# A change to a kernel

A Trainium2 kernel in raw Bass. Each change is traced through the code before it is run; then its result is given, and at the end why.

## The inputs

From the reference program:

~~~python
kernel_name = 'mk_metaformer_d1_conv_nhwc256_391ef7'
~~~

The reference program's inputs, by name, type and shape:

~~~text
x: float32 [4, 64, 64, 256]
L0_ffn_W_gat: float32 [256, 16]
L0_ffn_att_src: float32 [4, 4]
L0_ffn_att_dst: float32 [4, 4]
L0_ffn_b_gat: float32 [16]
L0_ffn_ln_gamma: float32 [16]
L0_ffn_ln_beta: float32 [16]
L0_ffn_W1: float32 [4, 256, 512]
L0_ffn_b1: float32 [4, 512]
L0_ffn_W2: float32 [4, 512, 256]
L0_ffn_b2: float32 [4, 256]
L0_ffn_edge_index: int32 [2, 1048576]
~~~

## The kernel

This version passes the check below. Parts that the changes do not touch are left out, as marked.

~~~python
import numpy as np
import concourse.bass as bass
from concourse import mybir
F32 = mybir.dt.float32
BF16 = mybir.dt.bfloat16
I32 = mybir.dt.int32
ALU = mybir.AluOpType
ACT = mybir.ActivationFunctionType
AX = mybir.AxisListType
P = 128
IMAGES, SIDE, D = 4, 64, 256
M = SIDE * SIDE
TOKENS = IMAGES * M
TILES = TOKENS // P
PAIRS = TILES // 2
PAIRS_OF_IMAGE = M // P // 2
DC = D // P
BANK = 512
CORR_CHUNKS = M // BANK
EXPERTS, HEADS, HID = 4, 4, 512
HC = HID // P
GAT = HEADS * EXPERTS
TAB = HEADS + GAT + HEADS
LN_C_EPS, LN_T_EPS, LN_G_EPS = 1e-6, 1e-5, 1e-5
EDGES = 1048576
ECOLS = EDGES // P
ECHUNK = 512
EQ = 4
CHUNK = EQ * P
MAX_CHUNKS = EDGES // CHUNK + TILES
CHUNK_COLS = (MAX_CHUNKS + 8 + P - 1) // P
# ... lines 32 to 35 left out
MASKED = -1.0e30
SUPER = P
GROUPS = SUPER // 4
# ... lines 39 to 46 stand in the diff
C_BEFORE = C_WINDOW + 2 * P - 1
C_PICK = C_BEFORE + 3 * GROUPS
C_LIFT = C_PICK + GROUPS
C_ALL = C_LIFT + 1
C_NET = C_ALL
WIRES = P
# ... lines 53 to 67 left out
    for at in range(0, WIRES, 2 * p):
# ... lines 69 to 74 left out
TICKS = len(GROUP_STAGES) + 1
# ... lines 76 to 95 left out
def shape_constants():
    c = np.zeros((P, C_TOTAL), np.float32)
    r = np.arange(P)
# ... lines 99 to 105 stand in the diff
    c[:, C_BEFORE:C_BEFORE + 3 * GROUPS] = r[:, None] < 4 * (np.arange(3 * GROUPS) % GROUPS)[None, :]
    g = r[:3 * GROUPS]
# ... lines 108 to 145 left out
class Tally:
    def __init__(self, engine, sem, base=0):
        self.engine, self.sem, self.base, self.n = engine, sem, base, 0
    def mark(self, instruction):
        self.n += 1
        return instruction.then_inc(self.sem, 1)
    def wait(self):
        self.engine.wait_ge(self.sem, self.base + self.n)
    def then(self, instruction):
        self.mark(instruction)
        self.wait()
class Buffers:
    pass
def build(nc, x, w_gat, att_src, att_dst, b_gat, ln_gamma, ln_beta, w1, b1, w2, b2, edges, consts, out):
    sb = nc.alloc_sbuf_tensor
    sem = nc.alloc_semaphore
    def scratch(name, shape, dt=F32):
        return nc.dram_tensor(name, shape, dt, kind="Internal").ap()
    settled = [sem(f"settled_{e}") for e in ("vector", "gpsimd", "sync", "tensor")]
    xnt_d = scratch("xnt_d", [P, DC, TOKENS])
    hk_d = scratch("hk_d", [P, DC, TOKENS])
    x2_d = scratch("x2_d", [TILES, P, D])
    y_d = scratch("y_d", [TILES, P, EXPERTS * D])
    table_d = scratch("table_d", [TOKENS, TAB])
# ... lines 170 to 172 left out
    chunk_tile_d = scratch("chunk_tile_d", [CHUNK_COLS, P], I32)
    loops_d = scratch("loops_d", [1, 2], I32)
# ... lines 175 to 184 stand in the diff
    cst = sb("cst", [P, C_ALL], F32)
    net = sb("net", [P, TICKS, WIRES], F32)
# ... lines 187 to 193 stand in the diff
    psum = nc.alloc_psum_tensor("psum", [P, 8, BANK], F32)
    ident = cst[:, C_IDENT:C_IDENT + P]
    ones = cst[:, C_ONES:C_ONES + P]
    iota = cst[:, C_IOTA:C_IOTA + P]
    def carve(first, shape, dt=F32):
        n = int(np.prod(shape))
        width = n if dt in (F32, I32) else n // 2
        v = arena[:, first:first + width]
        if dt is not F32:
            v = v.bitcast(dt)
        if len(shape) == 2:
            return v.rearrange("p (a b) -> p a b", a=shape[0])
        if len(shape) == 3:
            return v.rearrange("p (a b c) -> p a b c", a=shape[0], b=shape[1])
        return v
    b = Buffers()
    b.arena, b.att_dst, b.att_src, b.b1, b.b1s, b.b2 = (
        arena, att_dst, att_src, b1, b1s, b2)
    b.b2s, b.b_gat, b.carve, b.chunk_tile_d, b.consts, b.counts = (
        b2s, b_gat, carve, chunk_tile_d, consts, counts)
    b.cst, b.edges, b.eps, b.gat, b.gathered_d, b.ident = (
        cst, edges, eps, gat, gathered_d, ident)
    b.iota, b.iota_bf, b.ln_beta, b.ln_gamma, b.loops_d, b.ones = (
        iota, iota_bf, ln_beta, ln_gamma, loops_d, ones)
    b.ones_bf, b.order_bf, b.out_t, b.place_d, b.psum, b.rank_bf = (
        ones_bf, order_bf, out_t, place_d, psum, rank_bf)
    b.sb, b.sem, b.settled, b.sorted_d, b.table_d, b.w1 = (
        sb, sem, settled, sorted_d, table_d, w1)
    b.w1s, b.w2, b.w2s, b.w_gat, b.words_d, b.wtab = (
# ... lines 223 to 229 stand in the diff
    segment_max(nc, b)
# ... lines 231 to 233 left out
def prepare(nc, b):
    sem, carve, psum = b.sem, b.carve, b.psum
    const_in, weight_in = sem("const_in"), sem("weight_in")
    consts_cast = sem("consts_cast")
# ... lines 238 to 243 left out
    xt_out = [sem(f"xt_out{s}") for s in range(2)]
# ... lines 245 to 252 stand in the diff
    hi4 = carve(at + 3072, [ECHUNK], I32)
# ... lines 254 to 259 stand in the diff
    xn = [carve(at + 8704 + 1024 * s, [4, D]) for s in range(2)]
    xt = [b.xnt[:, :, s * 512:s * 512 + 512] for s in range(2)]
# ... lines 262 to 277 left out
    with nc.Block() as block:
        @block.sync
        def _(sp):
            sp.dma_start(b.cst[:], b.consts[:, 0:C_ALL]).then_inc(const_in, 16)
            sp.dma_start(b.net[:].rearrange("p t w -> p (t w)"), b.consts[:, C_NET:]).then_inc(const_in, 16)
            for n, v in enumerate((b.att_src.rearrange("h e -> (h e)"), b.att_dst.rearrange("h e -> (h e)"), b.b_gat,
                                   b.ln_gamma, b.ln_beta)):
                sp.dma_start(b.gat[:, n, :], v.rearrange("(o k) -> o k", o=1).broadcast_to([P, GAT])).then_inc(
# ... lines 286 to 288 left out
            with sp.Fori(0, N_E) as i:
                for s in range(2):
                    sp.wait_ge(edges_read, (i * 2 + s) if s == 0 else i * 2)
                    col = (i * 2 + s) * ECHUNK
# ... lines 293 to 300 stand in the diff
            for s in range(2):
                sp.dma_start(xs[s], x_q[s]).then_inc(x_in[s], 16)
            with sp.Fori(0, N_X) as i:
                for s in range(2):
                    sp.wait_ge(turned_copied, i * 2 + s + 1)
                    tok = (i * 2 + s) * 512
                    sp.dma_start(b.xnt_d[:, :, bass.ds(tok, 512)], xt[s]).then_inc(xt_out[s], 16)
                    sp.dma_start(b.hk_d[:, :, bass.ds(tok, 512)], ht[s]).then_inc(xt_out[s], 16)
# ... lines 309 to 315 stand in the diff
                sp.wait_ge(x_in[s], 16 * (N_X + 1))
        @block.vector
        def _(dve):
            t = Tally(dve, dve_step)
            nc.vector.memset(b.eps[:, 0:1], LN_C_EPS)
            nc.vector.memset(b.eps[:, 1:2], LN_T_EPS)
# ... lines 322 to 340 stand in the diff
                    t = Tally(dve, dve_step, base=k * STEPS + base)
# ... lines 342 to 354 stand in the diff
                        cols = slice(u * 64, u * 64 + 64)
                        nc.vector.tensor_tensor(hot16[h], hi4[:, cols].unsqueeze(2).broadcast_to([P, 64, 16]),
                                                b.iota[:, 0:16].unsqueeze(1).broadcast_to([P, 64, 16]), ALU.is_equal)
                        nc.vector.tensor_tensor(hot8[h], lo3[:, cols].unsqueeze(2).broadcast_to([P, 64, 8]),
                                                     b.iota[:, 0:8].unsqueeze(1).broadcast_to([P, 64, 8]),
                                                     ALU.is_equal).then_inc(hot_ready, 1)
                    dve.wait_ge(hot_used, (k + 1) * SUBS)
                    dve.wait_ge(edges_read, k)
                    nc.vector.tensor_tensor(b.counts[:], b.counts[:], psum[:, 0, 0:64], ALU.add).then_inc(
# ... lines 364 to 366 left out
            with dve.Fori(0, N_X) as i:
                for s in range(2):
# ... lines 369 to 374 left out
                    dve.sem_inc(b.settled[0], 1)
# ... lines 376 to 378 left out
                    nc.vector.tensor_scalar(var, mv[:, s, :, 1], LN_C_EPS, None, ALU.add).then_inc(stats_ready, 1)
# ... lines 380 to 414 left out
        def _(act):
# ... lines 416 to 419 left out
            with act.Fori(0, N_E) as i:
                for s in range(2):
                    k = i * 2 + s
                    act.wait_ge(words_made, k + 1)
                    act.dma_start(b.words_d[:, bass.ds(k * ECHUNK, ECHUNK)], words[:, s, :]).then_inc(word_out[s], 16)
            with act.Fori(0, N_X) as i:
                for s in range(2):
# ... lines 427 to 431 left out
                    for c in range(DC):
                        nc.scalar.activation(xt[s][:, c, :], psum[:, xt_bank[s][c], :], ACT.Copy)
                        last = nc.scalar.activation(ht[s][:, c, :], psum[:, ht_bank[s][c], :], ACT.Copy)
# ... lines 435 to 447 stand in the diff
    digits = carve(at + 3392, [2, P], BF16)
# ... lines 449 to 457 left out
    loops_i = carve(at + 3018, [2], I32)
# ... lines 459 to 470 stand in the diff
    place_made, small_made = sem("place_made"), sem("small_made")
    hot_ready, count_ready, count_copied, base_sum_ready, carry_sum_ready, carry_ready = (
        sem("rank_hot_ready"), sem("count_ready"), sem("count_copied"), sem("base_sum_ready"),
# ... lines 474 to 483 stand in the diff
                                    b.cst[:, C_FOLD:C_FOLD + 16].unsqueeze(2).broadcast_to([P, 16, 8]),
                                    ALU.mult).then_inc(fold_ready, 1)
# ... lines 486 to 491 left out
            nc.vector.tensor_scalar(carry[:, 0, :], starts, float(CHUNK), None, ALU.mult).then_inc(base_ready, 1)
# ... lines 493 to 498 left out
            t.then(nc.vector.tensor_tensor(before, ends.unsqueeze(1).broadcast_to([P, CHUNK_COLS, P]),
                                           b.cst[:, C_CID:C_CID + CHUNK_COLS].unsqueeze(2).broadcast_to(
                                               [P, CHUNK_COLS, P]), ALU.is_le))
            t.then(nc.vector.tensor_reduce(tile_f, before, AX.X, ALU.add))
# ... lines 503 to 513 stand in the diff
                    dve.wait_ge(base_sum_ready, k + 1)
                    t = Tally(dve, digit_step, base=k * 5)
                    t.then(nc.vector.tensor_copy(base_i[0:3 * GROUPS, :], psum[0:3 * GROUPS, 6, 0:P]))
                    for d in range(3):
                        r = slice(d * GROUPS, (d + 1) * GROUPS)
                        t.then(nc.vector.tensor_scalar(digit_i[r, :], base_i[r, :], 8 * d, 255,
                                                       ALU.logical_shift_right, ALU.bitwise_and))
# ... lines 521 to 530 stand in the diff
                t.then(nc.vector.tensor_scalar(over, v, BIG, 2.0 * BIG, ALU.is_lt, ALU.mult))
                if n >= 2:
                    dve.wait_ge(place_out[n % 2], 16)
# ... lines 534 to 539 stand in the diff
            nc.tensor.matmul(psum[:, 0, 0:P], b.ones, spread.rearrange("p a c -> p (a c)"), start=True,
                             stop=True).then_inc(totals_ready, 1)
            pe.wait_ge(base_ready, 1)
            def count(slot, g, bank):
                for j in range(4 * g, 4 * g + 4):
# ... lines 545 to 550 stand in the diff
                nc.tensor.matmul(psum[0:3 * GROUPS, 6, 0:P], lies_before, count_bf, start=True, stop=False)
                nc.tensor.matmul(psum[0:3 * GROUPS, 6, 0:P], b.ones[0:1, 0:3 * GROUPS], carry[0:1, s, :], start=False,
# ... lines 553 to 556 left out
            def ranks(k, s, first):
                bases(k, s)
                pe.wait_ge(digit_step, (k + 1) * 5)
                for g in range(GROUPS):
                    hs = hot[s][:, 4 * g:4 * g + 4, :]
                    out = psum[:, g % 4, :]
                    if not first or g >= 4:
                        pe.wait_ge(rank_used, k * GROUPS + (g - 3) if g >= 3 else k * GROUPS - (3 - g))
# ... lines 565 to 567 left out
                    for q in range(3):
                        nc.tensor.matmul(out[:, (q + 1) * P:], b.ones_bf[:],
# ... lines 570 to 596 stand in the diff
            with nc.allow_non_contiguous_dma("a few words"):
                sp.dma_start(b.chunk_tile_d.rearrange("q p -> p q"), tile_i).then_inc(small_out, 16)
            sp.dma_start(b.loops_d[:, :], loops_i[0:1, :]).then_inc(small_out, 16)
            for n in range(4):
                sp.wait_ge(place_made, n + 1)
                sp.dma_start(b.place_d[:, n * quarter:(n + 1) * quarter], place_i[:, n % 2, :]).then_inc(
# ... lines 603 to 606 left out
def pool_rows(nc, b):
    sem, carve, psum, sb = b.sem, b.carve, b.psum, b.sb
# ... lines 609 to 624 left out
    var = sb("var", [P, 2], F32)
    rs = sb("rs", [P, 2], F32)
# ... lines 627 to 633 stand in the diff
    carried = [sem(f"carried{g}") for g in range(2)]
    picked, resid_in, x2_ready, x2_out = sem("picked"), sem("resid_in"), sem("x2_ready"), sem("x2_out")
# ... lines 636 to 650 left out
    STEPS = 8
# ... lines 652 to 657 left out
        at = [min(PER_PAIR * n // FRONT_STEPS, PER_PAIR) for n in (step, step + 1)]
        return [divmod(n, TICKS) for n in range(*at)]
    with nc.Block() as block:
        @block.sync
        def _(sp):
            def load_rows(i):
                sp.dma_start(rows[:], b.xnt_d[:, :, bass.ds(i * (2 * P), 2 * P)]).then_inc(rows_in, 16)
# ... lines 665 to 677 left out
                sp.wait_ge(tn_ready, i + 1)
                sp.dma_start(x2[:], of(x_p, nxt)).then_inc(resid_in, 16)
# ... lines 680 to 685 stand in the diff
            for image in range(1, IMAGES + 1):
                first = PAIRS_OF_IMAGE * (image - 1) - 3 + (image > 1)
# ... lines 688 to 691 left out
                if image < IMAGES:
# ... lines 693 to 695 left out
                    sp.dma_start(b.xnt[:], b.hk_d[:, :, image * M:(image + 1) * M]).then_inc(hk_in, 16)
# ... lines 697 to 704 left out
        def _(pe):
            def front(i, j, t):
                if j == 0 and t == 0:
                    pe.wait_ge(hk_in, (i // PAIRS_OF_IMAGE + 1) * 16)
                    pe.wait_ge(rows_in, (i + 1) * 16)
                for s in range(SLOTS):
                    before = j * TICKS + t
# ... lines 712 to 716 left out
                    flat = z[s][:].rearrange("p n q -> p (n q)")
# ... lines 718 to 748 left out
            def table(i):
# ... lines 750 to 766 left out
            def down(i, e):
                pe.wait_ge(gelu_ready, (i * EXPERTS + (e + 1)) * HC)
# ... lines 769 to 792 left out
            for j in range(ROUNDS):
# ... lines 794 to 799 stand in the diff
            period(PAIRS - 1, False, True)
# ... lines 801 to 806 left out
        def _(dve):
            def residual(i):
# ... lines 809 to 816 left out
                dve.sem_inc(b.settled[0], 1)
# ... lines 818 to 859 left out
        def _(act):
            def front(i, j, t):
                for s in range(SLOTS):
                    act.wait_ge(fe_ready[s], i * PER_PAIR + (j * TICKS + t + 1))
                    bank = psum[:, 2 * s:2 * s + 2, :]
                    flat = z[s][:].rearrange("p n q -> p (n q)").rearrange("p (n q) -> p n q", n=2)
                    if t == 0:
                        last = nc.scalar.activation(flat, bank, ACT.Abs, bias=b.cst[:, C_LIFT:C_LIFT + 1],
                                                    scale=1.0 / D)
                    elif t < TICKS - 1:
                        last = nc.scalar.activation(flat, bank, ACT.Abs)
                    else:
# ... lines 872 to 875 left out
                        last = nc.scalar.activation(fresh_v[:, :, at:at + UNIT_GROUPS * WIRES], bank, ACT.Copy,
                                                    bias=-1.0)
# ... lines 878 to 896 left out
            def table(i):
# ... lines 898 to 962 left out
        def _(pool):
            per_sem = SCAT // SCAT_SEMS
            with pool.Fori(0, ECOLS // SCAT // 2) as i:
                for s in range(2):
# ... lines 967 to 973 left out
                    pool.sem_inc(b.settled[1], 1)
# ... lines 975 to 979 left out
            for k in range(SCAT_SEMS):
                pool.wait_ge(scattered[k], ECOLS // SCAT_SEMS * 16)
# ... lines 982 to 987 left out
def segment_max(nc, b):
    sem, carve, psum = b.sem, b.carve, b.psum
    table = carve(0, [TILES, TAB])
    top = carve(TILES * TAB, [TILES, HEADS])
    at = TILES * (TAB + HEADS)
# ... lines 993 to 998 left out
    best = [carve(at + 16 * s + 12, [HEADS]) for s in range(2)]
# ... lines 1000 to 1005 stand in the diff
    source_ready, spread_ready, turned, best_ready, dve_step = (
        sem("source_ready"), sem("spread_ready"), sem("max_turned"), sem("best_ready"), sem("dve_step_max"))
# ... lines 1008 to 1011 left out
    with nc.Block() as block:
        @block.sync
        def _(sp):
            sp.dma_start(tiles_i[0:1, :], b.chunk_tile_d.rearrange("q p -> (q p)").rearrange("(o k) -> o k", o=1)
# ... lines 1016 to 1024 stand in the diff
                    sp.wait_ge(source_ready, i * 2 + (s + 1))
                    sp.dma_start(word[s], chunk(sorted_c, i * 2 + (s + 2))).then_inc(word_in[s], 16)
# ... lines 1027 to 1031 left out
            for s in range(2):
                sp.wait_ge(word_in[s], (pairs + 1) * 16)
                sp.sem_inc(b.settled[2], 1)
                sp.wait_ge(store_out[s], pairs * 16)
                sp.sem_inc(b.settled[2], 1)
        @block.vector
        def _(dve):
            def take_apart(i, s):
                dve.wait_ge(word_in[s], (i + 1) * 16)
                nc.vector.tensor_scalar(source[s], word[s], 8, None, ALU.logical_shift_right)
                nc.vector.tensor_scalar(low[s], word[s], 255, None, ALU.bitwise_and).then_inc(source_ready, 1)
                dve.wait_ge(source_ready, i * 2 + (s + 1))
                nc.vector.tensor_tensor(other[s], b.iota.unsqueeze(1).broadcast_to([P, EQ, P]),
                                        low[s].unsqueeze(2).broadcast_to([P, EQ, P]),
# ... lines 1046 to 1054 stand in the diff
                for s in range(2):
                    for q in range(EQ):
# ... lines 1057 to 1059 left out
                    nc.vector.tensor_tensor(
                        spread[s], other[s].unsqueeze(1).broadcast_to([P, HEADS, EQ, P]),
                        got[s][:, :, 0:HEADS].rearrange("p q h -> p h q").unsqueeze(3).broadcast_to(
                            [P, HEADS, EQ, P]), ALU.add).then_inc(spread_ready, 1)
                    dve.wait_ge(spread_ready, i * 2 + (s + 1))
                    take_apart(i + 1, s)
                for s in range(2):
# ... lines 1067 to 1070 left out
                    dve.wait_ge(best_ready, i * 4 + (2 * s + 2))
                    t = top[:, bass.ds(tile, 1), :].rearrange("p o h -> p (o h)")
# ... lines 1073 to 1079 stand in the diff
                    pe.wait_ge(spread_ready, i * 2 + (s + 1))
                    pe.wait_ge(best_ready, i * 4 + (2 * s - 2 if s else 0))
                    for h in range(HEADS):
                        for q in range(EQ):
                            last = nc.tensor.transpose(psum[:, 4 * s + h, q * P:(q + 1) * P], spread[s][:, h, q, :],
                                                       b.ident)
# ... lines 1086 to 1092 stand in the diff
                    pool.wait_ge(source_ready, i * 2 + (s + 1))
                    pool.wait_ge(spread_ready, (i * 2 + s) if s == 0 else i * 2)
                    pool.wait_ge(store_out[s], i * 16)
                    pool.sem_inc(b.settled[1], 1)
                    for q in range(EQ):
                        pool.indirect_dma_start(
                            out=got[s][:, q, :], out_offset=None, in_=b.table_d[:, :],
                            in_offset=bass.IndirectOffsetOnAxis(ap=source[s][:, q:q + 1], axis=0),
                            bounds_check=TOKENS - 1, oob_is_err=False).then_inc(got_in[s][q], 16)
def segment_sum(nc, b):
    sem, carve, psum = b.sem, b.carve, b.psum
    W = HEADS + GAT
    table = carve(0, [TILES, TAB])
    top = carve(TILES * TAB, [TILES, HEADS])
    at = TILES * (TAB + HEADS)
    sums = carve(at, [TILES, W])
    info = carve(at + TILES * W, [TILES, 2 * HEADS])
# ... lines 1110 to 1113 left out
    raw = carve(at, [TILES, HEADS])
    at += TILES * HEADS
    R = range(SUM_SLOTS)
# ... lines 1117 to 1123 left out
    at += 80 * SUM_SLOTS
    hot = [carve(at + 512 * s, [EQ, P]) for s in R]
# ... lines 1126 to 1137 stand in the diff
    def chunk(view, c):
        return view[bass.ds(c, 1)].rearrange("o p q -> (o p) q")
    def leaky(dve, t, v):
        t.then(nc.vector.scalar_tensor_tensor(v, v, 0.2, v, ALU.mult, ALU.max))
    with nc.Block() as block:
        @block.sync
        def _(sp):
            sp.dma_start(tiles_i[0:1, :], b.chunk_tile_d.rearrange("q p -> (q p)").rearrange("(o k) -> o k", o=1)
                         ).then_inc(setup_in, 16)
            sp.dma_start(loops_i[0:1, :], b.loops_d[:, :]).then_inc(setup_in, 16)
            sp.wait_ge(setup_in, 32)
# ... lines 1149 to 1155 left out
            for s in R:
                sp.wait_ge(chunk_in[s], rounds * 32)
                sp.sem_inc(b.settled[2], 1)
        @block.vector
        def _(dve):
            t = Tally(dve, info_step)
            t.then(nc.vector.tensor_copy(info[:, :, 0:HEADS], table[:, :, HEADS + GAT:]))
# ... lines 1163 to 1169 stand in the diff
                first = i * N
                for s in R:
                    dve.wait_ge(chunk_in[s], (i + 1) * 32)
                    nc.vector.tensor_scalar(low[s], word[s], 255, None, ALU.bitwise_and).then_inc(low_ready, 1)
                for s in R:
                    dve.wait_ge(low_ready, first + (s + 1))
                    dve.wait_ge(summed, first)
                    nc.vector.tensor_tensor(hot[s], b.iota.unsqueeze(1).broadcast_to([P, EQ, P]),
                                            low[s].unsqueeze(2).broadcast_to([P, EQ, P]),
                                            ALU.is_equal).then_inc(hot_ready, 1)
                for s in R:
                    dve.wait_ge(looked_up, first + (s + 1))
# ... lines 1182 to 1186 left out
                for s in R:
                    dve.wait_ge(exp_ready, first + (s + 1))
                    nc.vector.tensor_tensor(
# ... lines 1190 to 1192 left out
                        ALU.mult).then_inc(value_ready, 1)
                for s in R:
                    dve.wait_ge(summed, first + (s + 1))
# ... lines 1196 to 1200 left out
        def _(pe):
# ... lines 1202 to 1204 left out
            with pe.Fori(0, rounds) as i:
                first = i * N
                for s in R:
                    pe.wait_ge(hot_ready, first + (s + 1))
                    pe.wait_ge(copied, first)
# ... lines 1210 to 1212 left out
                for s in R:
                    pe.wait_ge(copied, first + (s + 1))
                    pe.wait_ge(z_step, first * 3)
                    pe.wait_ge(added, first + 1)
# ... lines 1217 to 1222 left out
                for s in R:
                    pe.wait_ge(value_ready, first + (s + 1))
# ... lines 1225 to 1228 left out
        @block.scalar
# ... lines 1230 to 1235 stand in the diff
                    act.wait_ge(turned, first + (s + 1))
                    act.wait_ge(looked_up, first)
                    nc.scalar.activation(hot_t[s].rearrange("p q e -> p (q e)"), psum[:, s, :], ACT.Copy).then_inc(
                        copied, 1)
                for s in R:
                    act.wait_ge(z_step, (first + (s + 1)) * 3)
                    act.wait_ge(summed, first)
                    nc.scalar.activation(value[s][:, :, 0:HEADS], z[s], ACT.Exp).then_inc(exp_ready, 1)
def route(nc, b):
    sem, carve, psum = b.sem, b.carve, b.psum
    W = HEADS + GAT
    table = carve(0, [TILES, TAB])
    at = TILES * (TAB + HEADS)
    sums = carve(at, [TILES, W])
    info = carve(at + TILES * W, [TILES, 2 * HEADS])
# ... lines 1251 to 1330 left out
    sem, carve = b.sem, b.carve
# ... lines 1332 to 1409 left out
~~~

## The check

Each version is built for the chip and then run in the instruction-level simulator with its race detector on. The run must end, and the outputs must be finite and agree with the reference within bounds. A version can fail by a data race, a semaphore race, a deadlock, NaN or inf, wrong values, a read of memory that it has not written, or a refusal by the build. The simulator fills memory that was never written with NaN and refuses most reads of bytes that still belong to an earlier tile.

## Change 1, to the kernel above

~~~diff
--- before.py
+++ after.py
@@ -39,8 +39,11 @@
 SCAT = 128
 SCAT_SEMS = 8
 SUM_SLOTS = 4
+RING_GROUPS, LAG = 4, 2
+HI_AT = 7 * M + M // 2
+LOW_AT = HI_AT + (ECOLS + SUPER) // 2
 C_IDENT, C_RANK, C_ONES, C_IOTA = 0, P, 2 * P, 3 * P
-C_DIAG = 4 * P
+C_DIAG = 5 * P
 C_FOLD = C_DIAG + 64
 C_CID = C_FOLD + 16
 C_WINDOW = C_CID + CHUNK_COLS
@@ -99,7 +102,7 @@
     c[:, C_IDENT:C_IDENT + P] = np.eye(P)
     c[:, C_RANK:C_RANK + P] = (r[:, None] < r[None, :]) + BIG * np.eye(P)
     c[:, C_ONES:C_ONES + P] = 1.0
-    c[:, C_IOTA:C_IOTA + P] = r[None, :]
+    c[:, C_IOTA:C_IOTA + 2 * P] = np.arange(2 * P)[None, :]
     c[:, C_DIAG:C_DIAG + 64] = (r[:, None] // 16) == (np.arange(64)[None, :] // 8)
     c[:, C_FOLD:C_FOLD + 16] = (r[:, None] % 16) == np.arange(16)[None, :]
     c[:, C_WINDOW + P - 1] = 1.0
@@ -175,10 +178,10 @@
     gathered_d = scratch("gathered_d", [CHUNK_COLS * P, P, EQ * TAB])
     x_t = x.rearrange("b h w d -> (b h w) d").rearrange("(t p) d -> t p d", p=P)
     out_t = out.rearrange("b h w d -> (b h w) d").rearrange("(t p) d -> t p d", p=P)
-    arena = sb("arena", [P, 6 * M], F32)
-    xnt = sb("xnt", [P, DC, M], F32)
-    w1s = sb("w1s", [P, EXPERTS, DC, HID], F32)
-    w2s = sb("w2s", [P, EXPERTS, HC, D], F32)
+    arena = sb("arena", [P, 10 * M], F32)
+    xnt = arena[:, 6 * M:8 * M].rearrange("p (c m) -> p c m", c=DC)
+    w1s = arena[:, 8 * M:9 * M].rearrange("p (e c f) -> p e c f", e=EXPERTS, c=DC)
+    w2s = arena[:, 9 * M:10 * M].rearrange("p (e m f) -> p e m f", e=EXPERTS, m=HC)
     b1s = sb("b1s", [P, EXPERTS, HC], F32)
     b2s = sb("b2s", [EXPERTS, D], F32)
     wtab = sb("wtab", [P, DC, TAB], F32)
@@ -187,7 +190,9 @@
     gat = sb("gat", [P, 5, GAT], F32)
     rank_bf = sb("rank_bf", [P, P], BF16)
     ones_bf = sb("ones_bf", [P, P], BF16)
-    iota_bf = sb("iota_bf", [P, P], BF16)
+    iota_bf = sb("iota_bf", [P, 2, P], BF16)
+    many = sb("many", [P, TILES], F32)
+    last_row = sb("last_row", [P, TAB], F32)
     order_bf = sb("order_bf", [P, C_ALL - C_WINDOW], BF16)
     eps = sb("eps", [P, 3], F32)
     counts = sb("counts", [P, 64], F32)
@@ -223,7 +228,7 @@
         w1s, w2, w2s, w_gat, words_d, wtab)
     b.x2_d, b.x_t, b.xnt, b.xnt_d, b.y_d = (
         x2_d, x_t, xnt, xnt_d, y_d)
-    b.hk_d, b.net = hk_d, net
+    b.hk_d, b.net, b.many, b.last_row = hk_d, net, many, last_row
     prepare(nc, b)
     rank(nc, b)
     pool_rows(nc, b)
@@ -245,8 +250,9 @@
     stats_ready, std_ready, normed, turned, turned_copied = (
         sem("stats_ready"), sem("std_ready"), sem("normed"), sem("turned"), sem("turned_copied"))
     dve_step = sem("dve_step_prepare")
-    hi_all = carve(0, [ECOLS + SUPER], BF16)
-    at = (ECOLS + SUPER) // 2
+    hi_all = carve(HI_AT, [ECOLS + SUPER], BF16)
+    low_all = carve(LOW_AT, [ECOLS + SUPER], BF16)
+    at = 0
     src_in = carve(at, [2, ECHUNK], I32)
     dst_in = carve(at + 1024, [2, ECHUNK], I32)
     words = carve(at + 2048, [2, ECHUNK], I32)
@@ -254,6 +260,8 @@
     lo3 = carve(at + 3584, [ECHUNK], I32)
     lo7 = carve(at + 4096, [ECHUNK], I32)
     hi = carve(at + 4608, [ECHUNK], I32)
+    code = carve(at + 13312, [ECHUNK], I32)
+    beyond = carve(at + 13824, [ECHUNK], I32)
     hot16 = [carve(at + 5120 + 512 * s, [64, 16], BF16) for s in range(2)]
     hot8 = [carve(at + 6144 + 256 * s, [64, 8], BF16) for s in range(2)]
     xs = [carve(at + 6656 + 1024 * s, [4, D]) for s in range(2)]
@@ -293,8 +301,6 @@
                     sp.dma_start(src_in[:, s, :], edges_v[0, :, bass.ds(col, ECHUNK)]).then_inc(edge_in[s], 16)
                     sp.dma_start(dst_in[:, s, :], edges_v[1, :, bass.ds(col, ECHUNK)]).then_inc(edge_in[s], 16)
             for e in range(EXPERTS):
-                sp.dma_start(b.w1s[:, e], b.w1[e].rearrange("(c p) f -> p c f", p=P)).then_inc(weight_in, 16)
-                sp.dma_start(b.w2s[:, e], b.w2[e].rearrange("(m p) f -> p m f", p=P)).then_inc(weight_in, 16)
                 with nc.allow_non_contiguous_dma("biases by hidden unit"):
                     sp.dma_start(b.b1s[:, e, :], b.b1[e].rearrange("(m p) -> p m", p=P)).then_inc(weight_in, 16)
             sp.dma_start(b.b2s[:], b.b2[:, :]).then_inc(weight_in, 16)
@@ -309,7 +315,7 @@
                     nxt = ((i * 2 + s + 2) % (TILES // 4))
                     sp.dma_start(xs[s], x_q[bass.ds(nxt, 1)].rearrange("o p q d -> (o p) q d")).then_inc(x_in[s], 16)
             sp.wait_ge(fill_out, 64)
-            sp.wait_ge(weight_in, 16 * (3 * EXPERTS + 1))
+            sp.wait_ge(weight_in, 16 * (EXPERTS + 1))
             for s in range(2):
                 sp.wait_ge(xt_out[s], 32 * N_X)
                 sp.wait_ge(word_out[s], 16 * N_E)
@@ -322,19 +328,21 @@
             nc.vector.memset(b.eps[:, 2:3], LN_G_EPS)
             nc.vector.memset(fill, SENTINEL).then_inc(fill_ready, 1)
             nc.vector.memset(b.counts[:], 0.0)
-            nc.vector.memset(hi_all[:, ECOLS:], 200.0)
+            nc.vector.memset(hi_all[:, ECOLS:], 512.0)
+            nc.vector.memset(low_all[:, ECOLS:], 0.0)
             dve.wait_ge(const_in, 16 * 8)
             nc.vector.tensor_copy(b.rank_bf[:], b.cst[:, C_RANK:C_RANK + P])
             nc.vector.tensor_copy(b.ones_bf[:], b.ones)
             nc.vector.tensor_copy(b.order_bf[:], b.cst[:, C_WINDOW:C_ALL])
-            nc.vector.tensor_copy(b.iota_bf[:], b.iota).then_inc(consts_cast, 1)
+            nc.vector.tensor_copy(b.iota_bf[:].rearrange("p a c -> p (a c)"),
+                                  b.cst[:, C_IOTA:C_IOTA + 2 * P]).then_inc(consts_cast, 1)
             for c in range(DC):
                 for n, at_ in ((0, 0), (1, HEADS + GAT)):
                     t.then(nc.vector.tensor_tensor(tmp[:], b.wtab[:, c, HEADS:HEADS + GAT], b.gat[:, n, :], ALU.mult))
                     t.then(nc.vector.tensor_reduce(b.wtab[:, c, at_:at_ + HEADS],
                                                    tmp[:].rearrange("p (h e) -> p h e", h=HEADS), AX.X, ALU.add))
             base = t.n
-            STEPS = 1
+            STEPS = 5
             with dve.Fori(0, N_E) as i:
                 for s in range(2):
                     k = i * 2 + s
@@ -342,13 +350,18 @@
                     dve.wait_ge(edge_in[s], (i + 1) * 32)
                     dve.wait_ge(word_out[s], i * 16)
                     dst, src = dst_in[:, s, :], src_in[:, s, :]
-                    nc.vector.tensor_scalar(hi4, dst, 10, None, ALU.logical_shift_right)
-                    nc.vector.tensor_scalar(lo3, dst, 7, 7, ALU.logical_shift_right, ALU.bitwise_and)
+                    nc.vector.tensor_scalar(lo7, dst, P - 1, None, ALU.bitwise_and)
                     nc.vector.tensor_scalar(hi, dst, 7, None, ALU.logical_shift_right)
-                    nc.vector.tensor_scalar(lo7, dst, P - 1, None, ALU.bitwise_and)
+                    nc.vector.tensor_scalar(low_all[:, bass.ds(k * ECHUNK, ECHUNK)], lo7, 1.0, None, ALU.add)
                     t.then(nc.vector.tensor_scalar(words[:, s, :], src, float(TOKENS - 1), 256.0, ALU.min, ALU.mult))
-                    nc.vector.tensor_scalar(hi_all[:, bass.ds(k * ECHUNK, ECHUNK)], hi, 200.0, None, ALU.min)
+                    nc.vector.tensor_scalar(beyond, hi, float(TILES), 2.0 * TILES, ALU.is_ge, ALU.mult)
+                    t.then(nc.vector.tensor_scalar(code, src, float(TOKENS - 1), float(TILES), ALU.is_ge, ALU.mult))
+                    t.then(nc.vector.tensor_tensor(code, code, hi, ALU.add))
                     nc.vector.tensor_tensor(words[:, s, :], words[:, s, :], lo7, ALU.bitwise_or).then_inc(words_made, 1)
+                    t.then(nc.vector.tensor_tensor(code, code, beyond, ALU.add))
+                    nc.vector.tensor_scalar(hi_all[:, bass.ds(k * ECHUNK, ECHUNK)], code, 512.0, None, ALU.min)
+                    nc.vector.tensor_scalar(hi4, code, 3, None, ALU.logical_shift_right)
+                    t.then(nc.vector.tensor_scalar(lo3, code, 7, None, ALU.bitwise_and))
                     for u in range(SUBS):
                         h = u % 2
                         dve.wait_ge(hot_used, k * SUBS + max(u - 1, 0))
@@ -435,13 +448,20 @@
                     last.then_inc(turned_copied, 1)
 def rank(nc, b):
     sem, carve, psum = b.sem, b.carve, b.psum
-    hi_all = carve(0, [ECOLS + SUPER], BF16)
-    at = (ECOLS + SUPER) // 2
+    RING = 4 * RING_GROUPS
+    PAIR_OF_HOTS = 2 * SUPER * P
+    flat = b.arena[:].bitcast(BF16)
+    hot = [carve(s * SUPER * P // 2, [SUPER, P], BF16) for s in range(2)]
+    gone = carve(PAIR_OF_HOTS // 2, [RING, P], BF16)
+    steps = carve((PAIR_OF_HOTS + RING * P) // 2, [RING, P], BF16)
+    at = PAIR_OF_HOTS // 2 + RING * P
     places = carve(at, [ECOLS])
     at += ECOLS
-    hot = [carve(at, [SUPER, P], BF16),
-           b.xnt[:].rearrange("p c m -> p (c m)").bitcast(BF16)[:, 0:SUPER * P].rearrange("p (j c) -> p j c", c=P)]
-    at += SUPER * P // 2 - 2048
+    sums_of = [carve(at, [P + 2]), carve(at + 256, [P + 1]), carve(at + 512, [P])]
+    low_s = [carve(at + 768 + P * s, [P]) for s in range(2)]
+    at += 1024 - 2048
+    hi_all = carve(HI_AT, [ECOLS + SUPER], BF16)
+    low_all = carve(LOW_AT, [ECOLS + SUPER], BF16)
     count_bf = carve(at + 3072, [P], BF16)
     base_i = carve(at + 3136, [P], I32)
     digit_i = carve(at + 3264, [P], I32)
@@ -459,12 +479,12 @@
     tile_f = carve(at + 3020, [CHUNK_COLS])
     tile_i = carve(at + 3040, [CHUNK_COLS], I32)
     quarter = ECOLS // 4
-    over = b.xnt[:, 0, 0:quarter]
-    place_i = b.xnt[:, 1, :].bitcast(I32).rearrange("p (s n) -> p s n", s=2)
+    over = carve(0, [quarter])
+    place_i = carve(quarter, [2, quarter], I32)
     window = b.order_bf[:, 0:2 * P - 1]
     lies_before = b.order_bf[:, C_BEFORE - C_WINDOW:C_PICK - C_WINDOW]
     pick = b.order_bf[0:3 * GROUPS, C_PICK - C_WINDOW:C_ALL - C_WINDOW]
-    before = b.xnt[:, 0, :].rearrange("p (a c) -> p a c", c=P)[:, 0:CHUNK_COLS, :]
+    before = carve(0, [CHUNK_COLS, P])
     dve_step, fold_ready, totals_ready, base_ready = (
         sem("dve_step_rank"), sem("fold_ready"), sem("totals_ready"), sem("base_ready"))
     small_out, place_out = sem("small_out"), [sem(f"place_out{s}") for s in range(2)]
@@ -474,10 +494,18 @@
         sem("carry_sum_ready"), sem("carry_ready"))
     digit_step, rank_ready, rank_used = sem("digit_step"), sem("rank_ready"), sem("rank_used")
     SUPERS = ECOLS // SUPER
+    low_copied, step_ready, gone_used, gone_step, many_ready, many_turned = (
+        sem("low_copied"), sem("step_ready"), sem("gone_used"), sem("gone_step"), sem("many_ready"),
+        sem("many_turned"))
+    def hot_pair(slot, j):
+        here, there = slot * SUPER * P + j * P, PAIR_OF_HOTS + (j - 1) % RING * P
+        return flat[:, here:here + 2 * (there - here)].rearrange("p (two c) -> p two c", two=2)[:, :, 0:P]
     with nc.Block() as block:
         @block.vector
         def _(dve):
             t = Tally(dve, dve_step)
+            nc.vector.memset(b.many[:], 0.0)
+            nc.vector.memset(sums_of[0], 0.0)
             t.then(nc.vector.tensor_tensor(masked, b.counts[:], b.cst[:, C_DIAG:C_DIAG + 64], ALU.mult))
             t.then(nc.vector.tensor_reduce(fold, masked.rearrange("p (j l) -> p l j", l=8), AX.X, ALU.add))
             nc.vector.tensor_tensor(spread, fold.unsqueeze(1).broadcast_to([P, 16, 8]),
@@ -503,11 +531,26 @@
             nc.vector.tensor_scalar(tile_i, tile_f, float(TILES - 1), None, ALU.min).then_inc(small_made, 1)
             def one_hot(slot, n, super_):
                 for j in range(4 * n, 4 * n + 4):
-                    last = nc.vector.tensor_scalar(hot[slot][:, j, :], b.iota_bf[:],
-                                                   hi_all[:, bass.ds(super_ * SUPER + j, 1)], None, ALU.is_equal)
+                    tile = hi_all[:, bass.ds(super_ * SUPER + j, 1)]
+                    if slot == 0 and j == 0:
+                        nc.vector.tensor_scalar(hot[slot][:, j, :], b.iota_bf[:, 0, :], tile, None, ALU.is_equal)
+                        last = nc.vector.tensor_scalar(gone[:, (j - 1) % RING, :], b.iota_bf[:, 1, :], tile, None, ALU.is_equal)
+                    else:
+                        last = nc.vector.tensor_scalar(hot_pair(slot, j), b.iota_bf[:], tile, None, ALU.is_equal)
                 last.then_inc(hot_ready, 1)
+            def add_gone(k):
+                dve.wait_ge(gone_used, (k + 1) * GROUPS)
+                t = Tally(dve, gone_step, base=k * 3)
+                sums, first, second = sums_of
+                t.then(nc.vector.tensor_copy(sums[:, 0:P], psum[:, 5, 0:P]))
+                t.then(nc.vector.tensor_tensor(first, sums[:, 0:P + 1], sums[:, 1:P + 2], ALU.subtract))
+                t.then(nc.vector.tensor_tensor(second, first[:, 0:P], first[:, 1:P + 1], ALU.subtract))
+                nc.vector.tensor_tensor(b.many[:], b.many[:], second, ALU.add).then_inc(many_ready, 1)
             for n in range(GROUPS):
+                if n >= RING_GROUPS:
+                    dve.wait_ge(gone_used, n - RING_GROUPS + 1)
                 one_hot(0, n, 0)
+            dve.wait_ge(gone_used, GROUPS + 1 - RING_GROUPS)
             with dve.Fori(0, SUPERS // 2) as i:
                 for s in range(2):
                     k = i * 2 + s
@@ -521,10 +564,13 @@
                     t.mark(nc.vector.tensor_copy(digits[0:3 * GROUPS, s, :], digit_i[0:3 * GROUPS, :]))
                     for g in range(GROUPS):
                         one_hot(1 - s, g, k + 1)
+                        dve.wait_ge(gone_used, (k + 1) * GROUPS + g + 2 - RING_GROUPS)
                         dve.wait_ge(rank_ready, k * GROUPS + g + 1)
                         nc.vector.tensor_reduce(places[:, bass.ds(k * SUPER + g * 4, 4)],
                                                 psum[:, g % 4, :].rearrange("p (q c) -> p q c", c=P), AX.X,
                                                 ALU.max).then_inc(rank_used, 1)
+                        if g == 1:
+                            add_gone(k)
             dve.wait_ge(rank_used, SUPERS * GROUPS)
             for n in range(4):
                 v = places[:, n * quarter:(n + 1) * quarter]
@@ -534,6 +580,8 @@
                 nc.vector.scalar_tensor_tensor(place_i[:, n % 2, :], v, -BIG, over, ALU.add, ALU.add).then_inc(
                     place_made, 1)
                 dve.wait_ge(place_made, n + 1)
+            dve.wait_ge(many_turned, 1)
+            nc.vector.tensor_copy(b.many[:], psum[:, 5, 0:P])
         @block.tensor
         def _(pe):
             pe.wait_ge(fold_ready, 1)
@@ -545,6 +593,15 @@
                     last = nc.tensor.matmul(psum[:, bank, 0:P], window[:, P - 1 - j:2 * P - 1 - j], hot[slot][:, j, :],
                                             start=(j == 0), stop=(j == SUPER - 1))
                 return last
+            def gone_by_token(super_, g, first=False):
+                n = super_ * GROUPS + g
+                pe.wait_ge(step_ready, n + 1)
+                if g == 0 and not first:
+                    pe.wait_ge(gone_step, super_ * 3 - 2)
+                for j in range(4 * g, 4 * g + 4):
+                    last = nc.tensor.matmul(psum[:, 5, 0:P], gone[:, (j - 1) % RING, :], steps[:, j % RING, :],
+                                            start=(j == 0), stop=(j == SUPER - 1))
+                last.then_inc(gone_used, 1)
             def bases(k, s):
                 pe.wait_ge(count_copied, k + 1)
                 pe.wait_ge(carry_ready, k)
@@ -570,27 +627,55 @@
                                          hs[:, q:q + 1, :].broadcast_to([P, 3 - q, P]), start=False, stop=False)
                     nc.tensor.matmul(out, b.rank_bf[:], hs, start=False, stop=True).then_inc(rank_ready, 1)
                     pe.wait_ge(hot_ready, (k + 1) * GROUPS + (g + 1))
-                    last = count(1 - s, g, 4 + (1 - s))
-                last.then_inc(count_ready, 1)
+                    last = count(1 - s, g, 4)
+                    if g == GROUPS - 1:
+                        last.then_inc(count_ready, 1)
+                    if g >= LAG:
+                        gone_by_token(k + 1, g - LAG)
+                for g in range(GROUPS - LAG, GROUPS):
+                    gone_by_token(k + 1, g)
             for g in range(GROUPS):
                 pe.wait_ge(hot_ready, g + 1)
                 last = count(0, g, 4)
-            last.then_inc(count_ready, 1)
+                if g == GROUPS - 1:
+                    last.then_inc(count_ready, 1)
+                if g >= LAG:
+                    gone_by_token(0, g - LAG, True)
+            for g in range(GROUPS - LAG, GROUPS):
+                gone_by_token(0, g, True)
             ranks(0, 0, True)
             ranks(1, 1, False)
             with pe.Fori(1, SUPERS // 2) as i:
                 for s in range(2):
                     ranks(i * 2 + s, s, False)
+            pe.wait_ge(many_ready, SUPERS)
+            nc.tensor.transpose(psum[:, 5, 0:P], b.many[:], b.ident).then_inc(many_turned, 1)
         @block.scalar
         def _(act):
+            def steps_of(super_, s):
+                if not isinstance(super_, int):
+                    act.wait_ge(step_ready, super_ * GROUPS)
+                nc.scalar.activation(low_s[s], low_all[:, bass.ds(super_ * SUPER, SUPER)], ACT.Copy).then_inc(
+                    low_copied, 1)
+                act.wait_ge(low_copied, super_ + 1)
+                for g in range(GROUPS):
+                    n = super_ * GROUPS + g
+                    if not (isinstance(n, int) and n < RING_GROUPS):
+                        act.wait_ge(gone_used, n - (RING_GROUPS - 1))
+                    for j in range(4 * g, 4 * g + 4):
+                        last = nc.scalar.activation(steps[:, j % RING, :], b.iota, ACT.Relu,
+                                                    bias=low_s[s][:, j:j + 1], scale=-1.0)
+                    last.then_inc(step_ready, 1)
+            steps_of(0, 0)
             with act.Fori(0, SUPERS // 2) as i:
                 for s in range(2):
                     k = i * 2 + s
                     act.wait_ge(count_ready, k + 1)
                     act.wait_ge(carry_sum_ready, k)
-                    nc.scalar.activation(count_bf, psum[:, 4 + s, 0:P], ACT.Copy).then_inc(count_copied, 1)
+                    nc.scalar.activation(count_bf, psum[:, 4, 0:P], ACT.Copy).then_inc(count_copied, 1)
                     act.wait_ge(carry_sum_ready, k + 1)
                     nc.scalar.activation(carry[0:1, 1 - s, :], psum[0:1, 7, 0:P], ACT.Copy).then_inc(carry_ready, 1)
+                    steps_of(k + 1, 1 - s)
         @block.sync
         def _(sp):
             sp.wait_ge(small_made, 1)
@@ -627,7 +712,7 @@
     rt = sb("rt", [P, 2], F32)
     word_s = sb("word_s", [P, 2, SCAT], I32)
     place_s = sb("place_s", [P, 2, SCAT], I32)
-    hk_in, rows_in = sem("hk_in"), sem("rows_in")
+    hk_in, rows_in, weight_in = sem("hk_in"), sem("rows_in"), sem("ffn_weight_in")
     fe_ready = [sem(f"fe_ready{s}") for s in range(SLOTS)]
     fe_copied = [sem(f"fe_copied{s}") for s in range(SLOTS)]
     sorted_ = [sem(f"sorted{g}") for g in range(2)]
@@ -680,6 +765,9 @@
             sp.dma_start(b.xnt[:], b.hk_d[:, :, 0:M]).then_inc(hk_in, 16)
             load_rows(0)
             sp.dma_start(x2[:], of(x_p, 0)).then_inc(resid_in, 16)
+            for e in range(EXPERTS):
+                sp.dma_start(b.w1s[:, e], b.w1[e].rearrange("(c p) f -> p c f", p=P)).then_inc(weight_in, 16)
+                sp.dma_start(b.w2s[:, e], b.w2[e].rearrange("(m p) f -> p m f", p=P)).then_inc(weight_in, 16)
             for i in range(2):
                 first_stages_done(i)
                 load_rows(i + 1)
@@ -794,6 +882,7 @@
                 for t in range(TICKS):
                     front(0, j, t)
             period(0, True, False)
+            pe.wait_ge(weight_in, 32 * EXPERTS)
             period(1, True, True)
             with pe.Fori(2, PAIRS - 1) as i:
                 period(i, True, True)
@@ -1000,6 +1089,9 @@
     got = [carve(at + 32 + 96 * s, [EQ, TAB]) for s in range(2)]
     other = [carve(at + 224 + 512 * s, [EQ, P]) for s in range(2)]
     spread = [carve(at + 1248 + 2048 * s, [HEADS, EQ, P]) for s in range(2)]
+    none = carve(at + 1248 + 4096, [TILES])
+    counted = carve(at + 1248 + 4096 + TILES, [TILES, HEADS])
+    counted_step = sem("max_counted_step")
     setup_in, word_in, store_out = (sem("max_setup_in"), [sem(f"word_in{s}") for s in range(2)],
                                     [sem(f"gathered_out{s}") for s in range(2)])
     got_in = [[sem(f"got_in{s}_{q}") for q in range(EQ)] for s in range(2)]
@@ -1016,9 +1108,10 @@
                          ).then_inc(setup_in, 16)
             sp.dma_start(loops_i[0:1, :], b.loops_d[:, :]).then_inc(setup_in, 16)
             sp.dma_start(table, b.table_d.rearrange("(t p) f -> p t f", p=P)).then_inc(setup_in, 16)
+            sp.dma_start(b.last_row[:], b.table_d[TOKENS - 1:TOKENS, :].broadcast_to([P, TAB])).then_inc(setup_in, 16)
             for s in range(2):
                 sp.dma_start(word[s], sorted_c[s]).then_inc(word_in[s], 16)
-            sp.wait_ge(setup_in, 48)
+            sp.wait_ge(setup_in, 64)
             pairs = sp.value_load(loops_i[0:1, 0:1], min_val=1, max_val=MOST_PAIRS)
             with sp.Fori(0, pairs) as i:
                 for s in range(2):
@@ -1046,9 +1139,14 @@
                                         ALU.not_equal).then_inc(dve_step, 1)
                 dve.wait_ge(dve_step, (i * 2 + s) * 2 + 1)
                 nc.vector.tensor_scalar(other[s], other[s], MASKED, None, ALU.mult).then_inc(dve_step, 1)
-            dve.wait_ge(setup_in, 48)
+            dve.wait_ge(setup_in, 64)
             pairs = dve.value_load(loops_i[0:1, 0:1], min_val=1, max_val=MOST_PAIRS)
-            nc.vector.tensor_copy(top, table[:, :, 0:HEADS]).then_inc(best_ready, 1)
+            t = Tally(dve, counted_step)
+            t.then(nc.vector.tensor_scalar(none, b.many[:], 0.0, MASKED, ALU.is_equal, ALU.mult))
+            t.then(nc.vector.tensor_tensor(counted, none.unsqueeze(2).broadcast_to([P, TILES, HEADS]),
+                                           b.last_row[:, 0:HEADS].unsqueeze(1).broadcast_to([P, TILES, HEADS]),
+                                           ALU.add))
+            nc.vector.tensor_tensor(top, counted, table[:, :, 0:HEADS], ALU.max).then_inc(best_ready, 1)
             for s in range(2):
                 take_apart(0, s)
             with dve.Fori(0, pairs) as i:
@@ -1073,7 +1171,7 @@
                     nc.vector.tensor_tensor(t, t, best[s], ALU.max).then_inc(best_ready, 1)
         @block.tensor
         def _(pe):
-            pe.wait_ge(setup_in, 48)
+            pe.wait_ge(setup_in, 64)
             pairs = pe.value_load(loops_i[0:1, 0:1], min_val=1, max_val=MOST_PAIRS)
             with pe.Fori(0, pairs) as i:
                 for s in range(2):
@@ -1086,7 +1184,7 @@
                     last.then_inc(turned, 1)
         @block.gpsimd
         def _(pool):
-            pool.wait_ge(setup_in, 48)
+            pool.wait_ge(setup_in, 64)
             pairs = pool.value_load(loops_i[0:1, 0:1], min_val=1, max_val=MOST_PAIRS)
             with pool.Fori(0, pairs) as i:
                 for s in range(2):
@@ -1126,12 +1224,15 @@
     at += 512 * SUM_SLOTS
     hot_t = [carve(at + 512 * s, [EQ, P]) for s in R]
     at += 512 * SUM_SLOTS
+    less = carve(at, [TILES, HEADS])
+    at += TILES * HEADS
     assert at <= 6 * M
     sem_ = lambda n: sem("sum_" + n)
     setup_in, chunk_in = sem_("setup_in"), [sem_(f"chunk_in{s}") for s in R]
     info_step, low_ready, hot_ready, turned, copied, looked_up, z_step, exp_ready, value_ready, summed, added = (
         sem_("info_step"), sem_("low_ready"), sem_("hot_ready"), sem_("turned"), sem_("copied"), sem_("looked_up"),
         sem_("z_step"), sem_("exp_ready"), sem_("value_ready"), sem_("summed"), sem_("added"))
+    counted_exp = sem_("counted_exp")
     sorted_c = b.sorted_d.rearrange("(c p q) o -> c p (q o)", p=P, q=EQ)
     N = SUM_SLOTS
     MOST = (MAX_CHUNKS + N) // N
@@ -1163,7 +1264,21 @@
             t.then(nc.vector.tensor_tensor(raw, top, info[:, :, 0:HEADS], ALU.add))
             leaky(dve, t, raw)
             t.then(nc.vector.tensor_copy(info[:, :, HEADS:], raw))
-            nc.vector.memset(sums, 0.0).then_inc(added, 1)
+            t.then(nc.vector.tensor_tensor(less, info[:, :, 0:HEADS],
+                                           b.last_row[:, 0:HEADS].unsqueeze(1).broadcast_to([P, TILES, HEADS]),
+                                           ALU.add))
+            leaky(dve, t, less)
+            t.then(nc.vector.tensor_tensor(less, less, raw, ALU.subtract))
+            t.then(nc.vector.tensor_scalar(less, less, 0.0, None, ALU.min))
+            dve.wait_ge(counted_exp, 1)
+            t.then(nc.vector.tensor_tensor(sums[:, :, 0:HEADS], less,
+                                           b.many[:].unsqueeze(2).broadcast_to([P, TILES, HEADS]), ALU.mult))
+            for h in range(HEADS):
+                for e in range(EXPERTS):
+                    f = HEADS + h * EXPERTS + e
+                    last = nc.vector.tensor_scalar(sums[:, :, f], sums[:, :, h], b.last_row[:, f:f + 1], None,
+                                                   ALU.mult)
+            last.then_inc(added, 1)
             dve.wait_ge(setup_in, 32)
             rounds = dve.value_load(loops_i[0:1, 1:2], min_val=1, max_val=MOST)
             with dve.Fori(0, rounds) as i:
@@ -1230,6 +1345,8 @@
         def _(act):
             act.wait_ge(setup_in, 32)
             rounds = act.value_load(loops_i[0:1, 1:2], min_val=1, max_val=MOST)
+            act.wait_ge(info_step, 8)
+            nc.scalar.activation(less, less, ACT.Exp).then_inc(counted_exp, 1)
             with act.Fori(0, rounds) as i:
                 first = i * N
                 for s in R:
~~~

### Trace

1. The hunks in order.
 - Constants: `HI_AT` = 7·4096+2048 = 30720, `LOW_AT` = 30720+4160 = 34880, and `C_DIAG` up by 128. The iota constant becomes 256 wide.
 - `arena` grows to 10·M and takes in `xnt`, `w1s`, `w2s`; `iota_bf` doubles; `many` and `last_row` are new.
 - prepare: `hi_all` moves, `at = 0`, `low_all`, `code` and `beyond` appear, weight loads leave, `STEPS = 5`, and the edge loop is rewritten.
 - rank: one-hot pairs, rings `gone` and `steps`, PSUM bank 5 as the new accumulator, count always in bank 4, six new semaphores, `many` turned at the end.
 - pool_rows: loads the FFN weights on a new `weight_in`.
 - segment_max: `last_row` load, `setup_in` 64, `top` seeded with a maximum.
 - segment_sum: `less`, `counted_exp`, `sums` seeded.

2. Space. The old arena, xnt, w1s and w2s were 6M+2M+4096+4096 words, that is 10M words, as now. Growth is `many` 512 B, `last_row` 96 B, `iota_bf` 256 B and `cst` 512 B. The full total cannot be formed, and the growth is small.

3. Do `hi_all` and `low_all` collide in prepare? They cover 30720 to 39040. `xt` uses `xnt` columns 0 to 1023 of each half, so words 24576 to 25600 and 28672 to 29696. The weights no longer land there in prepare. `ht` is left out. `code` and `beyond` cover 13312 to 14336; the neighbours on lines 262 to 277 are left out.

4. Encoding. `code` = hi, +128 when src ≥ TOKENS−1, +256 when hi ≥ 128; `hi_all` takes it capped at 512. Kept edges give 0 to 127, counted ones 128 to 255, and the rest at least 256. Integers to 256 are exact in bf16, and larger ones do not round below 256. `hi4 = code >> 3` is under 16 only for kept edges, so `counts` stays consistent with the one-hots.

5. The edge loop on VectorE, k = 0, instruction by instruction:
 `tensor_scalar(lo7, dst, P - 1, ...)`, no increment;
 `tensor_scalar(hi, dst, 7, ...)`, no increment;
 `tensor_scalar(low_all[...], lo7, 1.0, None, ALU.add)`;
 `t.then(... words ...)`, the first semaphore wait after the group.
 The third instruction reads `lo7`, written two instructions earlier. What completion signal lies between? The last waits are `edge_in` and `word_out`, both before `lo7` is written. The Tally wait comes after the read. Nothing orders the write before the read except issue order on one queue.

6. Does issue order suffice? The Trainium skill's VectorE page says the drain between ops does not make a same-engine read-after-write safe and that a semaphore is needed. It also reports that one intervening DVE op removed the stale read it measured; here `hi` intervenes. That is a timing observation and carries no completion signal. The rest of this loop orders such pairs: `beyond` reads `hi` after the `words` wait, `words | lo7` comes after three waits, and `hi_all` and `hi4` read `code` after a `t.then`. So `low_all` is the one unguarded dependent read, met at every k from 0 on.

7. Tally numbers: `words`, `code`, `code+hi`, `code+beyond`, `lo3` make 5 marks, equal to `STEPS`. `hi4` precedes the marked `lo3`, so the fifth wait covers it before `hot16` reads it.

8. `hot_pair` addresses, in bf16 elements. Slot 0, j = 1: here 128, there 32768, step 32640. Slot 0, j = 16: here 2048, there 34688, step 32640. Slot 0, j = 0 would step 34688, beyond the 16-bit figure the SBUF page gives, and is split into two instructions. Largest end is 2·34688−2048 = 67328, under 81920. The operand is legal.

9. The `gone` ring. Group n writes slots 4n−1 to 4n+2 mod 16, last read by group n−4, so `gone_used` ≥ n−3 is needed. Prologue n = 4 waits 1; before the loop the wait is GROUPS−3 for n = GROUPS; in the loop the value (k+1)·32+g−2 is n−2, which equals (n+1)−3. All match. `steps` waits `n - (RING_GROUPS - 1)` = n−3. This closes.

10. Deadlock question. PE issues gone group n after counting n+2, which needs hot groups through n+2; VectorE may write group n+3 with `gone_used` ≥ n. The lag of 2 fits a ring of 4. At the end of a super the tail issues groups 30 and 31. `add_gone(k)` waits (k+1)·32, already issued by the previous tail. PE at g = 2 wants `gone_step` ≥ 3k+1, supplied by `add_gone(k)` at g = 1. ScalarE copies count and carry before `steps_of(k + 1)`. No cycle appears.

11. Banks. Bank 5 restarts only after the copy that raises `gone_step`. Bank 4 is rewritten after `bases` waits `count_copied` k+1, so ScalarE has finished it. The final transpose follows `many_ready` ≥ SUPERS, and VectorE reads it after `many_turned`. No conflict is found.

12. Mathematics. Bank 5 sums relu(lo+1−c); with the two zero columns at 128 and 129 the second difference counts lo = c. Per super the sum stays under 128·128·128 = 2^21, exact in fp32. The transpose gives token by tile, which segment_max and segment_sum expect.

13. `over` and `place_i` cover words 0 to 6144, tiles 0 to 95 of `hot[0]`. The trailing counts of super 64 read `hot[0]` on PE; after the last `rank_ready` only group 31 (tiles 124 to 127) can remain, at 7936 and up. Disjoint.

14. Weights: 8 loads of 16 make 128 = `32 * EXPERTS`. Whether `period(0, True, False)` uses them is left out. `setup_in` has four loads, 64. In segment_sum the marks are copy, add, leaky, copy, add, leaky, subtract, min, which is 8, matching `info_step` 8; `counted_exp` orders ScalarE's return.

15. Weighing. Rings, banks, counts and arithmetic close. The open item is step 5: `low_all` reads `lo7` with no semaphore between writer and reader, in the first edge chunk on every schedule. The forecast is a data race reported by the detector. The remaining doubt is whether the detector treats the intervening `hi` as sufficient order.

Verdict before the run: it fails with a data race (chance of passing: 27 in 100).

### Result

The version failed with a data race.

~~~text
RaceCondition: Single-core race (core 0)
READ(arena) without proper synchronization with prior op WRITE(arena) which is DVE instruction #20, but this READ is only synchronized with DVE instructions through #19.
Prior Instruction I-194 : DVE TensorScalarPtr wait:S[word_out0]>=R[DVE_tmp_191] out=[dt.int32@arena_set+4096:[[40960, 128], [1, 512]]] in=[dt.int32@arena_set+1024:[[40960, 128], [1, 512]], 127] op0=AluOpType.bitwise_and reverse0=False op1=AluOpType.bypass reverse1=False apply_transpose=False is_tensor_scalar_addr=False is_scalar_tensor_tensor=False is_tensor_tensor_scan=False negate_second_output=False 
Current Instruction I-206 : DVE TensorScalarPtr out=[dt.bfloat16@arena_set:R[DVE_tmp_204][[81920, 128], [1, 512]]] in=[dt.int32@arena_set+4096:[[40960, 128], [1, 512]], 1] op0=AluOpType.add reverse0=False op1=AluOpType.bypass reverse1=False apply_transpose=False is_tensor_scalar_addr=False is_scalar_tensor_tensor=False is_tensor_tensor_scan=False negate_second_output=False 
~~~

## Trying a fix

Steps 5 and 15 found this fault. In the message, prior I-194 is the `bitwise_and` with 127 that writes `lo7` at byte 4096; current I-206 adds 1 to it for `low_all`, synchronized only through #19 although the writer is #20. The read belongs after the `words` wait.

~~~diff
--- before.py
+++ after.py
@@ -353,6 +353,6 @@
                     nc.vector.tensor_scalar(lo7, dst, P - 1, None, ALU.bitwise_and)
                     nc.vector.tensor_scalar(hi, dst, 7, None, ALU.logical_shift_right)
+                    t.then(nc.vector.tensor_scalar(words[:, s, :], src, float(TOKENS - 1), 256.0, ALU.min, ALU.mult))
                     nc.vector.tensor_scalar(low_all[:, bass.ds(k * ECHUNK, ECHUNK)], lo7, 1.0, None, ALU.add)
-                    t.then(nc.vector.tensor_scalar(words[:, s, :], src, float(TOKENS - 1), 256.0, ALU.min, ALU.mult))
                     nc.vector.tensor_scalar(beyond, hi, float(TILES), 2.0 * TILES, ALU.is_ge, ALU.mult)
                     t.then(nc.vector.tensor_scalar(code, src, float(TOKENS - 1), float(TILES), ALU.is_ge, ALU.mult))
~~~

The `words` instruction follows the writer of `lo7` on VectorE, so its Tally wait covers that write before `low_all` reads it, as it already does for `hi` before `beyond`. There are still five marks, so `STEPS` holds, and no buffer moves. Later waits in the chunk cover the moved write. The remaining risk is a second fault behind the first: the arena overlaps with left-out carves, the new rings, or the weight loads in `pool_rows`. Chance of passing: 69 in 100.

The patched version passed the check.

The run confirms the reordering; the patched version was not run on a chip. It cures the fault: the `words` wait now precedes the `low_all` read, with no wait added and nothing of the change given up. The read could also stand beside `hi_all`. The cause's "at byte 4096" is false: offsets count int32 elements, so `lo7` starts at word 4096, byte 16384. The untouched hunks were not tested alone.

## Why change 1 failed

The Trainium skill's VectorE page treats a same-engine read-after-write as needing a semaphore; the drain does not supply one. Before the change the `words` wait stood ahead of the `bitwise_or`, the printed reader of `lo7`.

Harm on a chip is unclear: the page measured stale reads between consecutive ops and found that one intervening op removed them. Here the `hi` op intervenes, but this pair was not run on a chip.

The trace in hindsight. The forecast before the change was run was right. Step 5 decided it by looking for a wait between write and read; step 6 supplied the rule. The result settles the doubt left in step 15: the detector does not take an intervening instruction as order.

Step 7's count of 5 marks still holds in the patched version. Step 3 leaves `ht` and the neighbours of `code` open on left-out lines, step 14 leaves open whether `period(0, True, False)` uses the weights, and step 2 formed no space total. No second fault showed when the patched version ran.

To carry over. When a new reader of an existing scratch tile is inserted into a run of Vector instructions, check that a semaphore wait covering the tile's write stands before the new read. A wait that protected the old reader may come too late for the new one.
